# A change to a kernel

A Trainium2 kernel in raw Bass. Each change is traced through the code before it is run; then its result is given, and at the end why.

## The inputs

The reference program's inputs, by name, type and shape:

~~~text
x: float32 [1250, 768]
src: int32 [41250]
dst: int32 [41250]
L0_gnn_Wsrc: float32 [2, 768, 768]
L0_gnn_bsrc: float32 [2, 768]
L0_gnn_Wdst: float32 [2, 768, 768]
L0_gnn_bdst: float32 [2, 768]
L0_gnn_attn: float32 [2, 8, 96]
L0_gnn_ln_w: float32 [2, 768]
L0_gnn_ln_b: float32 [2, 768]
L0_gnn_on_w: float32 [768]
L0_gnn_on_b: float32 [768]
L0_mix_W_qkv: float32 [768, 2304]
L0_mix_b_qkv: float32 [2304]
L0_mix_W_out: float32 [768, 768]
L0_mix_b_out: float32 [768]
L0_ffn_in_weight: float32 [384, 768]
L0_ffn_in_bias: float32 [384]
L0_ffn_out_weight: float32 [384, 768]
~~~

## The kernel

This version passes the check below. Parts that the changes do not touch are left out, as marked.

~~~python
from contextlib import ExitStack, contextmanager
import concourse.bass as bass
from concourse import mybir
F32, BF16, I32 = mybir.dt.float32, mybir.dt.bfloat16, mybir.dt.int32
ALU, ACT, AX = mybir.AluOpType, mybir.ActivationFunctionType, mybir.AxisListType
P = 128
N, D, E = 1250, 768, 41250
LAYERS, H = 2, 8
HD = D // H
NT = -(-N // P)
FULL = N // P
LAST = N - FULL * P
KC = D // P
HALF = D // 2
HK = P // H
HW = HD + 1
QUAD = 4
HX = HD + QUAD
TX = H * HX
HM = 4
HH = H // HM
# ... lines 22 to 25 left out
S = 32
QS = P // S
QS_BITS = 2
NS = NT * QS
# ... lines 30 to 36 left out
BANK = 512
FAR = 1e30
TINY = 1e-30
SLOPE = 0.2
# ... lines 41 to 49 left out
class Link:
    def __init__(self, engine, sem, at=0):
        self.engine, self.sem, self.at = engine, sem, at
    def __call__(self, instruction):
        self.at = self.at + 1
        instruction.then_inc(self.sem, 1)
        self.engine.wait_ge(self.sem, self.at)
def allocator(nc, ctx):
    def sb(name, shape, dtype=F32):
        return ctx.enter_context(nc.sbuf_tensor(name, shape, dtype))
    return sb
# ... lines 61 to 63 left out
        sems = [ctx.enter_context(nc.semaphore(name)) for name in names]
# ... lines 65 to 67 left out
            def _(sp):
                for s in sems:
                    sp.sem_clear(s)
def rows_of(ap, t):
    return ap[:, bass.ds(t, 1), :].rearrange("p o d -> p (o d)")
# ... lines 73 to 77 left out
    def __init__(self, sb, name, sems, count=NT):
        self.count = count
        self.stats = sb(name + "_stats", [P, 2 * count, 6])
        self.mean = sb(name + "_mean", [P, count])
        self.dev = sb(name + "_dev", [P, count, 4])
        self.var = sb(name + "_var", [P, count])
        self.rstd = sb(name + "_rstd", [P, count])
        self.work = sb(name + "_work", [P, count])
        self.stats_done, self.order, self.applied = sems
    @classmethod
    def names(cls, name):
        return [f"{name}_{s}" for s in cls.SIGNALS]
    def vector(self, dve, data, gain=None, offset=None):
        with dve.Fori(0, NT) as t:
            for half in range(2):
                dve.bn_stats(rows_of(self.stats, t * 2 + half),
                             rows_of(data[:, :, half * HALF:(half + 1) * HALF], t)).then_inc(self.stats_done, 1)
        dve.wait_ge(self.stats_done, 2 * NT)
        self.scales(Link(dve, self.order))
        self.apply(dve, data, gain, offset)
# ... lines 98 to 100 left out
        means, spreads = groups[:, :, :, 1], groups[:, :, :, 2]
# ... lines 102 to 111 left out
        for _ in range(ROOT_STEPS):
# ... lines 113 to 130 left out
def sort_edges(src, dst, nc, iota_p, src_pad, dst_pad, unsorted, src_raw, dst_raw, **_):
    C = RAW // ME
    with nc.If(nc.values_load(unsorted[0:1, 0:1], min_val=0, max_val=E) > 0):
        with ExitStack() as ctx:
# ... lines 135 to 144 left out
            ps = ctx.enter_context(nc.psum_tensor("so_ps", [P, G], F32))
# ... lines 146 to 186 left out
                def _(act):
                    with act.Fori(0, C) as c:
                        act.wait_ge(placed, c + 1)
                        act.wait_ge(place_seen, c + 1)
                        act.activation(place[:], ps[:], ACT.Copy).then_inc(place_ready, 1)
# ... lines 192 to 235 left out
        at = j * NM
# ... lines 237 to 246 left out
        ident=sb("ident", [P, P]),
# ... lines 248 to 250 left out
        nodes=sb("nodes", [P, NT, D]),
# ... lines 252 to 271 left out
        x_mix=dram("x_mix", [P, NT * D]),
    )
def by_head(ap):
    return ap.rearrange("p (g h r) -> p h g r", h=H, r=QUAD)
# ... lines 276 to 280 left out
JOINED, ALONE = ((0, 1), (2, 3)), (4, 5)
# ... lines 282 to 285 left out
def places_of(nc, engine, places, m, macros, count=NS):
# ... lines 287 to 296 left out
def attend(layer, sums, table, attn, local_rows, global_rows, run_flags, src_index, dst_local, first_dst, still_first, block_of, sum_of,
           iota_row, node_of, ident, head_mask, head_rows, quarter_mask, dst_rows, sems, nc, **_):
    with ExitStack() as ctx:
        def sb(name, shape, dtype=F32):
            return ctx.enter_context(nc.sbuf_tensor(f"{name}_{layer}", shape, dtype))
        def psum(name):
            return ctx.enter_context(nc.psum_tensor(f"{name}_{layer}", [P, BANK], F32))
# ... lines 304 to 316 left out
        spread = sb("at_spread", [P, G, H, S])
# ... lines 318 to 320 left out
        scaled = [spread[:].rearrange("p j h d -> p (j h d)")[:, k * HW:(k + 1) * HW] for k in range(HH)]
        turned = [psum(f"at_turned{c}") for c in range(BANKS)]
        heads = psum("at_heads")
        back = psum("at_back")
        total = [psum(f"at_total{b}") for b in range(2)]
# ... lines 326 to 333 left out
        def part(j):
            return total[j // 2][:, j % 2 * HH * HX:(j % 2 + 1) * HH * HX].rearrange("p (k d) -> p k d", k=HH)
        with nc.Block() as block:
# ... lines 337 to 389 left out
                def bend(m, b, c, first=False):
                    if not first:
                        act.wait_ge(heads_done, m)
                    act.wait_ge(turned_done, m * KC + (c + 1))
                    act.activation(relu[c][:], turned[chunk(b, c)][:], ACT.Relu, scale=attn_size[:, c:c + 1]).then_inc(bent, 1)
# ... lines 395 to 516 left out
            def _(dve):
# ... lines 518 to 623 left out
                step(dve.tensor_tensor(apart[:], known[:], first_max[:], ALU.subtract))
# ... lines 625 to 627 left out
                dve.wait_ge(added, NM * ADDS + ADDS)
                at = places_of(nc, mybir.EngineType.DVE, block_of, 0, 1)
                for j in range(1, G):
                    spare = sums[:, NS + j - 1, :].rearrange("p (k d) -> p k d", k=HH)
                    into = sums[:, bass.ds(at[j], 1), :].rearrange("p o (k d) -> p (o k) d", k=HH)
                    for k in range(HH):
                        dve.tensor_scalar(scaled[k], spare[:, k], merge[:, j, 0, k:k + 1], None, ALU.mult).then_inc(firsts, 1)
                    dve.wait_ge(firsts, step.at + HH)
                    for k in range(HH):
# ... lines 637 to 706 stand in the diff
def load_and_mix(x, src, dst, W_qkv, b_qkv, nodes_t, kv, wq, q_bias, wq_loaded, q_bias_loaded, nc, nodes, ident, iota_p, node_of, iota_row,
                 row_valid, head_mask, head_rows, quarter_mask, src_pad, dst_pad, unsorted, **_):
    with ExitStack() as ctx:
        sb = allocator(nc, ctx)
        w = [sb(f"mx_w{s}", [P, KC, D]) for s in range(2)]
# ... lines 712 to 714 left out
        head_of = sb("mx_head_of", [P, HM])
        zeros = sb("mx_zeros", [1, ME], I32)
        here_i, next_i = sb("mx_here_i", [EP, ER], I32), sb("mx_next_i", [EP, ER], I32)
        here, after, falls = sb("mx_here", [EP, ER]), sb("mx_after", [EP, ER]), sb("mx_falls", [EP, ER])
        count, ones = sb("mx_count", [EP, 1]), sb("mx_ones", [EP, P])
        shift = sb("mx_shift", [P, NT])
        turned = ctx.enter_context(nc.psum_tensor("mx_turned", [P, 2 * BANK], F32))
        key_ps = ctx.enter_context(nc.psum_tensor("mx_key_ps", [P, 2, BANK], F32))
        value_ps = ctx.enter_context(nc.psum_tensor("mx_value_ps", [P, 2, BANK], F32))
        kv_ps = ctx.enter_context(nc.psum_tensor("mx_kv_ps", [P, 2, BANK], F32))
# ... lines 725 to 733 left out
        norms = [Norm(sb, f"mx_norm{g}", (stats_done, order, None), n) for g, (_, n) in enumerate(PARTS)]
        with nc.Block() as block:
            @block.sync
            def _(sp):
                def load_x(g):
                    first, last = PARTS[g][0], min(sum(PARTS[g]), FULL)
# ... lines 740 to 773 left out
                def normalize(g):
                    first, n = PARTS[g]
                    act.wait_ge(scaled, g + 1)
                    for t in range(first, first + n):
                        act.activation(nodes[:, t, :], nodes[:, t, :], ACT.Identity, bias=shift[:, t:t + 1],
                                       scale=norms[g].rstd[:, t - first:t - first + 1]).then_inc(node_ready, 1)
                def copy_turned(t):
                    act.wait_ge(turned_done, t + 1)
                    act.activation(nodes_t[:, :, t * P:(t + 1) * P], turned[:, 0:D].rearrange("p (c n) -> p c n", c=KC), ACT.Copy).then_inc(turned_copied, 1)
# ... lines 783 to 805 left out
                def turn(t):
                    pe.wait_ge(node_ready, t + 1)
                    if t:
                        pe.wait_ge(turned_copied, t)
                    for c in range(KC):
                        last = pe.transpose(turned[:, c * P:(c + 1) * P], nodes[:, t, c * P:(c + 1) * P], ident[:])
                    last.then_inc(turned_done, 1)
# ... lines 813 to 925 left out
def mix_queries(W_qkv, nodes_t, kv, mixed_t, wq, q_bias, wq_loaded, q_bias_loaded, out_loads, nc, **_):
    with ExitStack() as ctx:
        sb = allocator(nc, ctx)
# ... lines 929 to 931 left out
        q_ps, num_ps, den_ps = ([ctx.enter_context(nc.psum_tensor(f"mx_{s}_ps{b}", [P, BANK], F32)) for b in range(2)]
                                for s in ("q", "num", "den"))
        zeroed, pair_ready, q_done, q_low, q_exp, q_ready, weighed, q_taken, out_taken, order = ctx.enter_context(signals(nc, ["mx2_" + s for s in (
            "zeroed", "pair_ready", "q_done", "q_low", "q_exp", "q_ready", "weighed", "q_taken", "out_taken", "order")]))
# ... lines 936 to 939 left out
            def _(sp):
                for f in range(2, PAIRS):
                    sp.wait_ge(q_done, (f - 1) * CH)
                    sp.dma_start(wq[f % 2][:], W_qkv[:, f * P:(f + 1) * P].rearrange("(c p) n -> p c n", p=P)).then_inc(wq_loaded[f % 2], 16)
                    if f == 2:
                        for to, what, loaded in out_loads:
                            sp.dma_start(to, what).then_inc(loaded, 16)
# ... lines 947 to 969 left out
            def _(act):
                for k in range(STEPS):
                    size = CUTS[k % CH][1]
                    act.wait_ge(q_low, k + 1)
                    act.activation(low[k % 2][:, 0:size], low[k % 2][:, 0:size], ACT.Exp).then_inc(q_exp, 1)
# ... lines 975 to 1009 left out
def mix_out_and_index(x, dst, w_out, out_bias, offset, out_loaded, mixed_t, total, x_mix, nc, ident, iota_p, node_of, iota_row, src_index,
                      dst_local, first_dst, still_first, block_of, sum_of, src_pad, dst_pad, local_rows, global_rows, run_flags, block_list, **_):
    with ExitStack() as ctx:
        sb = allocator(nc, ctx)
        part = [sb(f"mx_part{b}", [P, KC, P]) for b in range(2)]
        before = sb("ix_before", [1, 1])
        dst_i, dst_f, junk = sb("ix_dst_i", [EP, ER], I32), sb("ix_dst_f", [EP, ER]), sb("ix_junk", [EP, ER])
        count, ones = sb("ix_count", [EP, NS]), sb("ix_ones", [EP, P])
        start = sb("ix_start", [P, NS + 1])
        first = sb("ix_first", [P, NS + 1])
# ... lines 1020 to 1023 left out
        blk, blk_i, shift = sb("ix_blk", [P, COLS]), sb("ix_blk_i", [P, COLS], I32), sb("ix_shift", [P, COLS])
# ... lines 1025 to 1031 left out
        row, same, near, diff = (sb("ix_" + s, [1, NM, G]) for s in ("row", "same", "near", "diff"))
        spare = sb("ix_spare", [1, G])
        runs = sb("ix_runs", [P, COLS, 2, P], BF16)
        ps = ctx.enter_context(nc.psum_tensor("ix_ps", [P, 3, BANK], F32))
        out_ps = [ctx.enter_context(nc.psum_tensor(f"mx_out_ps{b}", [P, 2, BANK], F32)) for b in range(2)]
        part_ready, done, added, summed_up, kept, zeroed = ctx.enter_context(signals(nc, ["mx3_" + s for s in (
            "part_ready", "done", "added", "summed_up", "kept", "zeroed")]))
# ... lines 1039 to 1072 left out
            def _(pool):
                pool.memset(before[:], -2.0).then_inc(before_made, 1)
                pool.wait_ge(base_made, 1)
                for c in range(COLS):
                    for k, pad in enumerate((src_pad, dst_pad)):
                        pool.indirect_dma_start(rows_i[:, c, k, :], None, pad.rearrange("(e o) -> e o", o=1),
                                                bass.IndirectOffsetOnAxis(base_i[:, c:c + 1], 0)).then_inc(gathered, 16)
# ... lines 1080 to 1255 left out
def mix(x, src, dst, W_qkv, b_qkv, W_out, b_out, on_b, k):
    nc = k["nc"]
    with ExitStack() as ctx:
        sb = allocator(nc, ctx)
# ... lines 1260 to 1266 left out
        w_out, out_bias, offset = sb("mx_wo", [P, KC, D]), sb("mx_bo", [P, D]), sb("mx_offset", [P, D])
# ... lines 1268 to 1271 left out
        total = nodes_t[:].rearrange("p c n -> p (c n)").rearrange("p (t d) -> p t d", t=NT)
        mix_out_and_index(x, dst, w_out, out_bias, offset, out_loaded, mixed_t, total, **k)
class RowNorm:
    def __init__(self, sb, name, count):
        self.count = count
        self.total, self.centre, self.spread, self.var, self.rstd, self.work = (
            sb(f"{name}_{s}", [P, count]) for s in ("total", "centre", "spread", "var", "rstd", "work"))
    def scales(self, step):
        dve = step.engine
        step(dve.tensor_scalar(self.var[:], self.spread[:], 1.0 / D, LN_EPS, ALU.mult, ALU.add))
        step(dve.tensor_scalar(self.work[:].bitcast(I32), self.var[:].bitcast(I32), 1, None, ALU.arith_shift_right))
        step(dve.tensor_scalar(self.rstd[:].bitcast(I32), self.work[:].bitcast(I32), -1.0, ROOT_SEED, ALU.mult, ALU.add))
        for _ in range(ROOT_STEPS):
            step(dve.tensor_tensor(self.work[:], self.rstd[:], self.rstd[:], ALU.mult))
# ... lines 1286 to 1299 stand in the diff
             "loaded", "moved", "order", "averaged", "below", "exp_done", "lifted", "settled", "centred", "squared", "shrunk", "finished"))
    def load(self, sp):
        sp.dma_start(self.gain[:], self.ln_w[self.layer:self.layer + 1, :].broadcast_to([P, D])).then_inc(self.loaded, 16)
        sp.dma_start(self.offset[:], self.ln_b[self.layer:self.layer + 1, :].broadcast_to([P, D])).then_inc(self.loaded, 16)
    def move(self, pe, t):
        if t:
            pe.wait_ge(self.averaged, t)
        for k in range(HH):
            for m in range(HM):
                for q in range(QS):
                    last = pe.matmul(self.moved_ps[q * S:(q + 1) * S, k, m * HW:(m + 1) * HW], self.ident[:, m * S:(m + 1) * S],
                                     self.sums[:, q * NT + t, k * HW:(k + 1) * HW], start=True, stop=True)
        last.then_inc(self.moved, 1)
    def heads(self, ap):
        return ap.rearrange("p (k m d) -> p k m d", k=HH, m=HM)
    def take(self, step, t):
# ... lines 1316 to 1319 left out
        inverse = self.inverse[:].rearrange("p (k m) -> p k m", k=HH)
        step(dve.tensor_scalar(inverse, self.moved_ps[:, :, HD:HM * HW:HW], TINY, None, ALU.max))
        step(dve.reciprocal(inverse, inverse))
        if t > 1:
            dve.wait_ge(self.below, t - 1)
            dve.wait_ge(self.lifted, t - 1)
        dve.tensor_tensor(self.heads(self.mean[t % 2][:]), self.moved_ps[:, :, 0:HM * HW].rearrange("p k (m d) -> p k m d", m=HM)[:, :, :, 0:HD],
                          inverse.unsqueeze(3).broadcast_to([P, HH, HM, HD]), ALU.mult).then_inc(self.averaged, 1)
    def bend(self, act, t):
        act.wait_ge(self.averaged, t + 1)
        if t > 1:
            act.wait_ge(self.settled, t - 1)
        act.activation(self.bent[t % 2][:], self.mean[t % 2][:], ACT.Relu, scale=-1.0).then_inc(self.below, 1)
        act.wait_ge(self.below, t + 1)
        act.activation(self.bent[t % 2][:], self.bent[t % 2][:], ACT.Exp, scale=-1.0).then_inc(self.exp_done, 1)
    def lift(self, dve, t):
# ... lines 1336 to 1342 stand in the diff
        norm, i = self.norm_of(t)
        dve.wait_ge(self.exp_done, t + 1)
        dve.wait_ge(self.lifted, t + 1)
        dve.scalar_tensor_tensor(self.nodes[:, t, :], self.bent[t % 2][:], -1.0, self.nodes[:, t, :], ALU.add, ALU.add,
                                 accum_out=norm.total[:, i:i + 1]).then_inc(self.settled, 1)
        dve.wait_ge(self.settled, t + 1)
        dve.tensor_scalar(norm.centre[:, i:i + 1], norm.total[:, i:i + 1], -1.0 / D, None, ALU.mult).then_inc(self.centred, 1)
    def square(self, act, t):
        norm, i = self.norm_of(t)
        act.wait_ge(self.centred, t + 1)
        if t:
            act.wait_ge(self.squared, t)
        act.activation(self.junk[:], self.nodes[:, t, :], ACT.Square, bias=norm.centre[:, i:i + 1], accum_out=norm.spread[:, i:i + 1]).then_inc(self.squared, 1)
    def shrink(self, dve, t):
        norm, i = self.norm_of(t)
        dve.scalar_tensor_tensor(self.nodes[:, t, :], self.nodes[:, t, :], norm.centre[:, i:i + 1], self.gain[:], ALU.add, ALU.mult).then_inc(self.shrunk, 1)
    def close(self, dve, t, total=None):
        norm, i = self.norm_of(t)
# ... lines 1361 to 1368 stand in the diff
            if t + 1 < first + n:
                self.take(step, t + 1)
            self.add(dve, t)
            if t + 1 < first + n:
# ... lines 1373 to 1382 stand in the diff
        self.norms[g].scales(step)
        self.shrink(dve, first)
# ... lines 1385 to 1391 stand in the diff
        name = f"pr{layer}"
        room = sums[:].rearrange("p s d -> p (s d)")[:, 0:KC * D]
        w_src, bias = sb(name + "_w_src", [P, KC, D])[:], [sb(f"{name}_b{s}", [P, D]) for s in range(2)]
        if layer:
            w_dst, kept = room.rearrange("p (c n) -> p c n", c=KC), None
            node_t = [sb(f"{name}_node_t{b}", [P, KC, P])[:] for b in range(2)]
        else:
            w_dst, kept = sb(name + "_w_dst", [P, KC, D])[:], sums[:].rearrange("p s d -> p (s d)")[:, 0:NT * D]
            node_t = [kept[:, t * D:(t + 1) * D].rearrange("p (c n) -> p c n", c=KC) for t in range(NT)]
        attn_lin, prod = sb(name + "_attn_lin", [P, D]), sb(name + "_prod", [P, D])
        src_row = [sb(f"{name}_src_row{b}", [P, TX]) for b in range(2)]
        dst_row = sb(name + "_dst_row", [P, D])
        parts = [sb(f"{name}_parts{b}", [P, SPLIT, D], BF16) for b in range(2)]
        turned = ctx.enter_context(nc.psum_tensor(name + "_turned", [P, 2 * BANK], F32))
        ps = [ctx.enter_context(nc.psum_tensor(f"{name}_ps{b}", [P, 2, BANK], F32)) for b in range(2)]
        moved_ps = ctx.enter_context(nc.psum_tensor(name + "_moved_ps", [P, 2, BANK], F32))
        (src_w_loaded, dst_w_loaded, attn_loaded, attn_ready, bias_loaded, turned_done, node_t_ready, product_done, product_taken, row_ready, order,
         split_ready, split_done, ones_made) = (nc.alloc_semaphore(f"{name}_{s}") for s in (
# ... lines 1410 to 1416 stand in the diff
        with nc.Block() as block:
            @block.gpsimd
            def _(pool):
                for signal in worn:
                    pool.sem_clear(signal)
            @block.sync
            def _(sp):
                def load_w(into, w, loaded):
                    sp.dma_start(into, w[layer].rearrange("(c p) n -> p c n", p=P)).then_inc(loaded, 16)
# ... lines 1426 to 1450 left out
                for b in range(2):
                    sp.wait_ge(row_stored[b], 16 * NT // 2)
                    sp.wait_ge(parts_moved[b], MOVES * NT // 2)
            @block.scalar
            def _(act):
                def copy_turned(i):
                    act.wait_ge(turned_done, i + 1)
                    if i >= len(node_t):
                        act.wait_ge(product_done, i - len(node_t) + 1)
                    act.activation(buffer(i), turned[:, 0:D].rearrange("p (c n) -> p c n", c=KC), ACT.Copy).then_inc(node_t_ready, 1)
                def split(t):
                    if t > 1:
                        act.wait_ge(parts_moved[t % 2], MOVES * (t // 2))
# ... lines 1464 to 1471 stand in the diff
                        for t in range(first, first + n):
                            if t + 1 < first + n:
                                settle.bend(act, t + 1)
                            settle.square(act, t)
# ... lines 1476 to 1486 stand in the diff
                    if settle and t + 1 < NT:
                        copy_turned(NT + t + 1)
                    split(t)
            @block.tensor
            def _(pe):
                def turn(i):
                    t = i % NT
                    if settle and i < NT:
                        pe.wait_ge(settle.finished, t + 1)
                    if i:
                        pe.wait_ge(node_t_ready, i)
                    for c in range(KC):
                        last = pe.transpose(turned[:, c * P:(c + 1) * P], nodes[:, t, c * P:(c + 1) * P], ident[:])
                    last.then_inc(turned_done, 1)
                def product(i, w, moving=None):
# ... lines 1502 to 1505 left out
                    for half in range(2):
                        if half and moving is not None:
                            settle.move(pe, moving)
                        for c in range(KC):
                            last = pe.matmul(ps[i % 2][:, half, 0:HALF], buffer(i)[:, c, :], w[:, c, half * HALF:(half + 1) * HALF],
# ... lines 1511 to 1529 left out
            def _(dve):
# ... lines 1531 to 1538 left out
                def source(t):
                    row = src_row[t % 2]
# ... lines 1541 to 1557 left out
                if settle:
                    settle.part(settling, 0)
                    dve.wait_ge(bias_loaded, 32)
                    dve.wait_ge(attn_ready, 1)
                    settle.part(settling, 1, {4: lambda: source(0), 5: lambda: source(1)})
                    source(2)
                    settle.part(settling, 2, {7: lambda: source(3), 8: lambda: source(4)})
                    for t in range(5, NT):
                        source(t)
                else:
                    dve.wait_ge(bias_loaded, 32)
                    dve.wait_ge(attn_ready, 1)
                    for t in range(NT):
# ... lines 1571 to 1577 stand in the diff
        y = sb("fi_y", [P, NT, D])
        w_in_rows = sb("fi_w_in_rows", [P, HC, D])
        w_in = sb("fi_w_in", [P, KC, HID])
# ... lines 1581 to 1610 stand in the diff
                    sp.dma_start(out[t * P:t * P + n, :], y[0:n, t, :]).then_inc(stored, 16)
# ... lines 1612 to 1623 stand in the diff
                        act.wait_ge(hidden_done, t - 1)
                    act.activation(node_t[t % 2][:], turned[:, 0:D].rearrange("p (c n) -> p c n", c=KC), ACT.Copy).then_inc(node_t_ready, 1)
                def gelu(t):
                    act.wait_ge(hidden_done, t + 1)
                    if t > 1:
# ... lines 1629 to 1650 stand in the diff
                    pe.wait_ge(node_ready, t + 1)
                    if t:
                        pe.wait_ge(node_t_ready, t)
                    for c in range(KC):
                        last = pe.transpose(turned[:, c * P:(c + 1) * P], nodes[:, t, c * P:(c + 1) * P], ident[:])
                    last.then_inc(turned_done, 1)
                def hide(t):
                    pe.wait_ge(node_t_ready, t + 1)
                    if t > 1:
                        pe.wait_ge(hidden_ready, HC * (t - 1))
                    for n in range(HC):
                        for c in range(KC):
                            last = pe.matmul(hidden_ps[t % 2][:, n * P:(n + 1) * P], w_in[:, c, n * P:(n + 1) * P], node_t[t % 2][:, c, :],
                                             start=c == 0, stop=c == KC - 1)
# ... lines 1665 to 1677 stand in the diff
                        pe.wait_ge(w_ready, c)
# ... lines 1679 to 1738 stand in the diff
    with ExitStack() as ctx:
        k = persistent(nc, allocator(nc, ctx))
        mix(x, src, dst, W_qkv, b_qkv, W_out, b_out, on_b, k)
        sums = allocator(nc, ctx)("sums", [P, NS + G - 1, HH * HW])
        sems = attend_signals(nc)
        with ExitStack() as inner:
            dst_rows = inner.enter_context(nc.sbuf_tensor("dst_rows", [SP_ROWS, NS, D], BF16, side="right"))
# ... lines 1746 to 1753 stand in the diff
        + ['L0_ffn_' + n for n in ('in_weight', 'in_bias', 'out_weight')])
def kernel(**inputs):
    import numpy as _np
    import concourse.bacc as _bacc
    from concourse import mybir as _mybir
# ... lines 1759 to 1769 left out
~~~

## The check

Each version is built for the chip and then run in the instruction-level simulator with its race detector on. The run must end, and the outputs must be finite and agree with the reference within bounds. A version can fail by a data race, a semaphore race, a deadlock, NaN or inf, wrong values, a read of memory that it has not written, or a refusal by the build. The simulator fills memory that was never written with NaN and refuses most reads of bytes that still belong to an earlier tile. The race detector takes semaphore waits and drains, with what follows from them, as order. Queue order serves between TensorE's matmuls and transposes, except in the row-tile case below; on another engine it does not order a compute instruction's write after an earlier compute instruction's read, whatever the distance. It also counts as data races, when nothing orders them, two engines on one PSUM bank and 32-partition quadrant, reads included; two matmuls from different row tiles of one tiling mode into one bank and quadrant; and two Pool instructions in which different Q7 cores both read or both write the same 16 partitions, the cores being counted from each operand's start partition. A wait on an engine's compute instruction covers its earlier compute instructions. Most reads of SBUF or PSUM bytes last written under another tensor's name are refused, padding included.

## Change 1, to the kernel above

~~~diff
--- before.py
+++ after.py
@@ -637,70 +637,6 @@
                         dve.scalar_tensor_tensor(into[:, k], into[:, k], merge[:, j, 1, k:k + 1], scaled[k], ALU.mult, ALU.add).then_inc(firsts, 1)
                     step.at += 2 * HH
                     dve.wait_ge(firsts, step.at)
-def end_layer(layer, sums, ln_w, ln_b, sems, nc, nodes, **_):
-    with ExitStack() as ctx:
-        sb = allocator(nc, ctx)
-        norm = Norm(sb, "norm1", [nc.alloc_semaphore(s) for s in Norm.names("norm1")])
-        gain, offset = sb("el_gain", [P, D]), sb("el_offset", [P, D])
-        bend = [sb(f"el_bend{b}", [P, NT // 2 * HH, HD]) for b in range(2)]
-        moved = sb("el_moved", [P, NT, D])
-        inverse = sb("el_inverse", [P, NS * HH])
-        loaded, order, mean_ready, below, exp_done, elu_done, first_moved, last_moved, added = names = [nc.alloc_semaphore("el_" + s) for s in (
-            "loaded", "order", "mean_ready", "below", "exp_done", "elu_done", "first_moved", "last_moved", "added")]
-        sems += [*names, norm.stats_done, norm.order, norm.applied]
-        UNITS, PART = 2 * QS, NT // 2
-        MOVES = HM * 16
-        heads = moved[:].rearrange("p t (g m d) -> p (t g) m d", g=HH, m=HM)
-        means = sums[:].rearrange("p s (g d) -> p (s g) d", g=HH)
-        def rows_at(u):
-            at = (u % QS * NT + u // QS * PART) * HH
-            return slice(at, at + PART * HH)
-        with nc.Block() as block:
-            @block.sync
-            def _(sp):
-                sp.dma_start(gain[:], ln_w[layer:layer + 1, :].broadcast_to([P, D])).then_inc(loaded, 16)
-                sp.dma_start(offset[:], ln_b[layer:layer + 1, :].broadcast_to([P, D])).then_inc(loaded, 16)
-                for u in range(UNITS):
-                    q, at = u % QS, u // QS * PART * HH
-                    sp.wait_ge(elu_done, u + 3)
-                    for m in range(HM):
-                        sp.dma_start(heads[q * S:(q + 1) * S, at:at + PART * HH, m, :],
-                                     means[m * S:(m + 1) * S, rows_at(u), 0:HD]).then_inc(first_moved if u < QS else last_moved, 16)
-            @block.scalar
-            def _(act):
-                for u in range(UNITS):
-                    act.wait_ge(mean_ready, u + 1)
-                    act.wait_ge(elu_done, u + 1)
-                    act.activation(bend[u % 2][:], means[:, rows_at(u), 0:HD], ACT.Relu, scale=-1.0).then_inc(below, 1)
-                    act.wait_ge(below, u + 1)
-                    act.activation(bend[u % 2][:], bend[u % 2][:], ACT.Exp, scale=-1.0).then_inc(exp_done, 1)
-            @block.vector
-            def _(dve):
-                step = Link(dve, order)
-                step(dve.tensor_scalar(inverse[:], means[:, 0:NS * HH, HD], TINY, None, ALU.max))
-                step(dve.reciprocal(inverse[:], inverse[:]))
-                def average(u):
-                    features = means[:, rows_at(u), 0:HD]
-                    dve.tensor_tensor(features, features, inverse[:, rows_at(u)].unsqueeze(2)
-                                      .broadcast_to([P, PART * HH, HD]), ALU.mult).then_inc(mean_ready, 1)
-                def elu(u):
-                    features = means[:, rows_at(u), 0:HD]
-                    dve.wait_ge(exp_done, u + 1)
-                    dve.scalar_tensor_tensor(features, features, 0.0, bend[u % 2][:], ALU.max, ALU.add).then_inc(elu_done, 1)
-                dve.sem_inc(elu_done, 2)
-                average(0)
-                average(1)
-                for u in range(UNITS):
-                    if u + 2 < UNITS:
-                        average(u + 2)
-                    elu(u)
-                for part, part_moved in enumerate((first_moved, last_moved)):
-                    dve.wait_ge(part_moved, QS * MOVES)
-                    with dve.Fori(part * PART, (part + 1) * PART) as t:
-                        dve.scalar_tensor_tensor(rows_of(nodes, t), rows_of(moved, t), -1.0, rows_of(nodes, t), ALU.add, ALU.add).then_inc(added, 1)
-                dve.wait_ge(loaded, 32)
-                dve.wait_ge(added, NT)
-                norm.vector(dve, nodes, gain, offset)
 PARTS = ((0, 3), (3, 3), (6, 4))
 W_KV = 2 * D
 CUTS = [(at, min(BANK, NT * P - at)) for at in range(0, NT * P, BANK)]
@@ -1286,14 +1222,15 @@
             step(dve.scalar_tensor_tensor(self.work[:], self.work[:], -0.5, self.var[:], ALU.mult, ALU.mult))
             step(dve.scalar_tensor_tensor(self.rstd[:], self.work[:], 1.5, self.rstd[:], ALU.add, ALU.mult))
 class Settle:
-    def __init__(self, nc, sb, psum, name, layer, sums, nodes, ident, ln_w, ln_b):
+    def __init__(self, nc, sb, psum, name, layer, sums, nodes, ident, ln_w, ln_b, parts):
+        self.parts = parts
         self.layer, self.sums, self.nodes, self.ident, self.ln_w, self.ln_b = layer, sums, nodes, ident, ln_w, ln_b
         self.gain, self.offset = sb(name + "_gain", [P, D]), sb(name + "_offset", [P, D])
         self.mean = [sb(f"{name}_mean{b}", [P, D]) for b in range(2)]
         self.bent = [sb(f"{name}_bent{b}", [P, D]) for b in range(2)]
         self.junk = sb(name + "_junk", [P, D])
         self.inverse = sb(name + "_inverse", [P, H])
-        self.norms = [RowNorm(sb, f"{name}_norm{g}", n) for g, (_, n) in enumerate(PARTS)]
+        self.norms = [RowNorm(sb, f"{name}_norm{g}", n) for g, (_, n) in enumerate(parts)]
         self.moved_ps = psum
         (self.loaded, self.moved, self.order, self.averaged, self.below, self.exp_done, self.lifted, self.settled, self.centred, self.squared,
          self.shrunk, self.finished) = (nc.alloc_semaphore(f"{name}_{s}") for s in (
@@ -1336,7 +1273,7 @@
         dve.wait_ge(self.averaged, t + 1)
         dve.scalar_tensor_tensor(self.nodes[:, t, :], self.mean[t % 2][:], 0.0, self.nodes[:, t, :], ALU.max, ALU.add).then_inc(self.lifted, 1)
     def norm_of(self, t):
-        for g, (first, n) in enumerate(PARTS):
+        for g, (first, n) in enumerate(self.parts):
             if first <= t < first + n:
                 return self.norms[g], t - first
     def add(self, dve, t):
@@ -1361,8 +1298,8 @@
         dve.wait_ge(self.shrunk, t + 1)
         dve.scalar_tensor_tensor(self.nodes[:, t, :], self.nodes[:, t, :], norm.rstd[:, i:i + 1], self.offset[:], ALU.mult, ALU.add,
                                  accum_out=total).then_inc(self.finished, 1)
-    def part(self, step, g, behind=None, totals=None):
-        dve, (first, n) = step.engine, PARTS[g]
+    def part(self, step, g, behind=None, closed=None, totals=None):
+        dve, (first, n) = step.engine, self.parts[g]
         self.take(step, first)
         self.lift(dve, first)
         for t in range(first, first + n):
@@ -1373,10 +1310,10 @@
                 self.lift(dve, t + 1)
             if behind and t in behind:
                 behind[t]()
-        self.normalize(step, g, totals)
-    def normalize(self, step, g, totals=None):
+        self.normalize(step, g, closed, totals)
+    def normalize(self, step, g, closed=None, totals=None):
         dve = step.engine
-        first, n = PARTS[g]
+        first, n = self.parts[g]
         if g == 0:
             dve.wait_ge(self.loaded, 32)
         dve.wait_ge(self.squared, first + n)
@@ -1385,7 +1322,11 @@
         for t in range(first, first + n):
             if t + 1 < first + n:
                 self.shrink(dve, t + 1)
-            self.close(dve, t, None if totals is None else totals[g][:, t - first:t - first + 1])
+            self.close(dve, t, None if totals is None else totals[:, t - first:t - first + 1])
+            if closed and t > first:
+                closed(t - 1)
+        if closed:
+            closed(first + n - 1)
 def turnover(layer, Wsrc, bsrc, Wdst, bdst, attn, ln_w, ln_b, sums, dst_rows, worn, nc, ident, nodes, table, **_):
     with ExitStack() as ctx:
         sb = allocator(nc, ctx)
@@ -1410,7 +1351,7 @@
              "src_w_loaded", "dst_w_loaded", "attn_loaded", "attn_ready", "bias_loaded", "turned_done", "node_t_ready", "product_done",
              "product_taken", "row_ready", "order", "split_ready", "split_done", "ones_made"))
         row_stored, parts_moved = ([nc.alloc_semaphore(f"{name}_{s}{b}") for b in range(2)] for s in ("row_stored", "parts_moved"))
-        settle = Settle(nc, sb, moved_ps, f"se{layer}", layer - 1, sums, nodes, ident, ln_w, ln_b) if layer else None
+        settle = Settle(nc, sb, moved_ps, f"se{layer}", layer - 1, sums, nodes, ident, ln_w, ln_b, PARTS) if layer else None
         MOVES = SPLIT * QS * 16
         def buffer(i):
             return node_t[i % len(node_t)]
@@ -1464,8 +1405,9 @@
                     for s in range(SPLIT):
                         act.wait_ge(split_ready, SPLIT * t + s + 1)
                         act.activation(parts[t % 2][:, s, :], dst_row[:], ACT.Copy).then_inc(split_done, 1)
-                act.wait_ge(attn_loaded, 16)
-                act.activation(by_head(attn_lin[:]), dst_row[:].rearrange("p (h g r) -> p h g r", h=H, r=QUAD), ACT.Copy, scale=SLOPE).then_inc(attn_ready, 1)
+                def scale_attn():
+                    act.wait_ge(attn_loaded, 16)
+                    act.activation(by_head(attn_lin[:]), dst_row[:].rearrange("p (h g r) -> p h g r", h=H, r=QUAD), ACT.Copy, scale=SLOPE).then_inc(attn_ready, 1)
                 if settle:
                     for g, (first, n) in enumerate(PARTS):
                         settle.bend(act, first)
@@ -1476,11 +1418,14 @@
                             if g and t == first:
                                 copy_turned(first - 1)
                         copy_turned(first)
+                        if g == 0:
+                            scale_attn()
                         if g < 2:
                             copy_turned(first + 1)
                     for t in range(PARTS[2][0] + 1, NT + 1):
                         copy_turned(t)
                 else:
+                    scale_attn()
                     for t in range(NT):
                         copy_turned(t)
                 for t in range(NT):
@@ -1571,7 +1516,8 @@
                         source(t)
                 for t in range(NT):
                     destination(t)
-def finish(on_w, in_weight, in_bias, out_weight, out, nc, ident, nodes, x_mix, **_):
+LAST_PARTS = ((0, 3), (3, 3), (6, 2), (8, 2))
+def finish(on_w, in_weight, in_bias, out_weight, out, ln_w, ln_b, sums, nc, ident, nodes, x_mix, **_):
     with ExitStack() as ctx:
         sb = allocator(nc, ctx)
         gain = sb("fi_gain", [P, D])
@@ -1581,30 +1527,42 @@
         w_out = sb("fi_w_out", [P, HC, D])
         bias = sb("fi_bias", [P, HC])
         shift = sb("fi_shift", [P, NT])
+        junk = [sb(f"fi_junk{b}", [P, D]) for b in range(2)]
         node_t = [sb(f"fi_node_t{b}", [P, KC, P]) for b in range(2)]
         hidden = [sb(f"fi_hidden{b}", [P, HC, P]) for b in range(2)]
         turned = ctx.enter_context(nc.psum_tensor("fi_turned", [P, 2 * BANK], F32))
         hidden_ps = [ctx.enter_context(nc.psum_tensor(f"fi_hidden_ps{b}", [P, BANK], F32)) for b in range(2)]
-        out_ps = [ctx.enter_context(nc.psum_tensor(f"fi_out_ps{b}", [P, 2, BANK], F32)) for b in range(2)]
-        (gain_loaded, w_in_loaded, w_out_loaded, w_turned, w_ready, stats_done, order, applied, scaled, node_ready, turned_done, node_t_ready,
-         hidden_done, hidden_ready, out_done, added, stored) = ctx.enter_context(signals(nc, ["fi_" + s for s in (
-             "gain_loaded", "w_in_loaded", "w_out_loaded", "w_turned", "w_ready", "stats_done", "order", "applied", "scaled", "node_ready",
-             "turned_done", "node_t_ready", "hidden_done", "hidden_ready", "out_done", "added", "stored")]))
-        y_loaded = ctx.enter_context(signals(nc, [f"fi_y_loaded{g}" for g in range(len(PARTS))]))
-        norm_h, norm_y = ([Norm(sb, f"fi_{name}{g}", (stats_done, order, applied), n) for g, (_, n) in enumerate(PARTS)] for name in "hy")
+        out_ps = ctx.enter_context(nc.psum_tensor("fi_out_ps", [P, 2, BANK], F32))
+        moved_ps = ctx.enter_context(nc.psum_tensor("fi_moved_ps", [P, 2, BANK], F32))
+        (gain_loaded, w_in_loaded, w_out_loaded, w_turned, w_ready, order, h_centred, h_squared, h_shrunk, summed_up, y_centred, y_squared, scaled,
+         node_ready, turned_done, node_t_ready, hidden_done, hidden_ready, out_done, added, stored) = ctx.enter_context(signals(nc, ["fi_" + s for s in (
+             "gain_loaded", "w_in_loaded", "w_out_loaded", "w_turned", "w_ready", "order", "h_centred", "h_squared", "h_shrunk", "summed_up",
+             "y_centred", "y_squared", "scaled", "node_ready", "turned_done", "node_t_ready", "hidden_done", "hidden_ready", "out_done", "added",
+             "stored")]))
+        y_loaded = ctx.enter_context(signals(nc, [f"fi_y_loaded{g}" for g in range(len(LAST_PARTS))]))
+        norm_h, norm_y = ([RowNorm(sb, f"fi_{name}{g}", n) for g, (_, n) in enumerate(LAST_PARTS)] for name in "hy")
+        settle = Settle(nc, sb, moved_ps, "se", LAYERS - 1, sums, nodes, ident, ln_w, ln_b, LAST_PARTS)
+        def part_of(t):
+            for g, (first, n) in enumerate(LAST_PARTS):
+                if first <= t < first + n:
+                    return g, t - first
+        def column(ap, t):
+            i = part_of(t)[1]
+            return ap[:, i:i + 1]
         with nc.Block() as block:
             @block.sync
             def _(sp):
                 def load_y(g):
-                    tiles = slice(PARTS[g][0], sum(PARTS[g]))
+                    tiles = slice(LAST_PARTS[g][0], sum(LAST_PARTS[g]))
                     sp.dma_start(y[:, tiles, :], x_mix.rearrange("p (t d) -> p t d", t=NT)[:, tiles, :]).then_inc(y_loaded[g], 16)
+                sp.dma_start(w_in_rows[:], in_weight.rearrange("(c p) n -> p c n", p=P)).then_inc(w_in_loaded, 16)
+                settle.load(sp)
                 sp.dma_start(gain[:], on_w.rearrange("(o n) -> o n", o=1).broadcast_to([P, D])).then_inc(gain_loaded, 16)
                 load_y(0)
-                sp.dma_start(w_in_rows[:], in_weight.rearrange("(c p) n -> p c n", p=P)).then_inc(w_in_loaded, 16)
-                load_y(1)
                 sp.dma_start(w_out[:], out_weight.rearrange("(c p) n -> p c n", p=P)).then_inc(w_out_loaded, 16)
                 sp.dma_start(bias[:], in_bias.rearrange("(c p) -> p c", p=P), allow_slow_non_contiguous=True).then_inc(w_out_loaded, 16)
-                load_y(2)
+                for g in range(1, len(LAST_PARTS)):
+                    load_y(g)
                 for t in range(NT):
                     n = P if t < FULL else LAST
                     sp.wait_ge(added, t + 1)
@@ -1612,12 +1570,24 @@
                 sp.wait_ge(stored, 16 * NT)
             @block.scalar
             def _(act):
-                def normalize(g):
-                    first, n = PARTS[g]
+                def square_h(t):
+                    g = part_of(t)[0]
+                    act.wait_ge(h_centred, t + 1)
+                    if t:
+                        act.wait_ge(h_squared, t)
+                    act.activation(junk[0][:], nodes[:, t, :], ACT.Square, bias=column(norm_h[g].centre, t),
+                                   accum_out=column(norm_h[g].spread, t)).then_inc(h_squared, 1)
+                def square_y(t):
+                    g = part_of(t)[0]
+                    act.wait_ge(y_centred, t + 1)
+                    if t:
+                        act.wait_ge(y_squared, t)
+                    act.activation(junk[1][:], y[:, t, :], ACT.Square, bias=column(norm_y[g].centre, t),
+                                   accum_out=column(norm_y[g].spread, t)).then_inc(y_squared, 1)
+                def normalize(t):
+                    g = part_of(t)[0]
                     act.wait_ge(scaled, g + 1)
-                    for t in range(first, first + n):
-                        act.activation(nodes[:, t, :], y[:, t, :], ACT.Identity, bias=shift[:, t:t + 1],
-                                       scale=norm_y[g].rstd[:, t - first:t - first + 1]).then_inc(node_ready, 1)
+                    act.activation(nodes[:, t, :], y[:, t, :], ACT.Identity, bias=shift[:, t:t + 1], scale=column(norm_y[g].rstd, t)).then_inc(node_ready, 1)
                 def copy_turned(t):
                     act.wait_ge(turned_done, t + 1)
                     if t > 1:
@@ -1629,22 +1599,45 @@
                         act.wait_ge(out_done, t - 1)
                     for c in range(HC):
                         act.activation(hidden[t % 2][:, c, :], hidden_ps[t % 2][:, c * P:(c + 1) * P], ACT.Gelu, bias=bias[:, c:c + 1]).then_inc(hidden_ready, 1)
+                settle.bend(act, 0)
+                settle.bend(act, 1)
+                settle.square(act, 0)
                 for c in range(HC):
                     act.wait_ge(w_turned, c + 1)
                     act.activation(w_in[:, :, c * P:(c + 1) * P], turned[:, 0:D].rearrange("p (c n) -> p c n", c=KC), ACT.Copy).then_inc(w_ready, 1)
-                normalize(0)
-                copy_turned(0)
-                copy_turned(1)
-                act.wait_ge(w_out_loaded, 32)
-                gelu(0)
-                for t in range(NT):
-                    for g in range(1, len(PARTS)):
-                        if t + 2 == PARTS[g][0]:
-                            normalize(g)
-                    if t + 2 < NT:
-                        copy_turned(t + 2)
-                    if t + 1 < NT:
-                        gelu(t + 1)
+                settle.bend(act, 2)
+                settle.square(act, 1)
+                settle.square(act, 2)
+                for g, (first, n) in enumerate(LAST_PARTS):
+                    for t in range(first, first + n):
+                        square_h(t)
+                    if g:
+                        gelu(first - 1)
+                    for t in range(first, first + n):
+                        square_y(t)
+                    for t in range(first, first + n):
+                        normalize(t)
+                    copy_turned(first)
+                    if g == 0:
+                        act.wait_ge(w_out_loaded, 32)
+                    if g + 1 < len(LAST_PARTS):
+                        after, more = LAST_PARTS[g + 1]
+                        settle.bend(act, after)
+                        copy_turned(first + 1)
+                        settle.bend(act, after + 1)
+                        settle.square(act, after)
+                        gelu(first)
+                        if more > 2:
+                            settle.bend(act, after + 2)
+                        for t in range(after + 1, after + more):
+                            settle.square(act, t)
+                        if n > 2:
+                            copy_turned(first + 2)
+                            gelu(first + 1)
+                    else:
+                        copy_turned(first + 1)
+                        gelu(first)
+                        gelu(first + 1)
             @block.tensor
             def _(pe):
                 def turn(t):
@@ -1665,13 +1658,15 @@
                     last.then_inc(hidden_done, 1)
                 def put_out(t):
                     pe.wait_ge(hidden_ready, HC * (t + 1))
-                    if t > 1:
-                        pe.wait_ge(added, t - 1)
+                    if t:
+                        pe.wait_ge(added, t)
                     for half in range(2):
                         for c in range(HC):
-                            last = pe.matmul(out_ps[t % 2][:, half, 0:HALF], hidden[t % 2][:, c, :], w_out[:, c, half * HALF:(half + 1) * HALF],
+                            last = pe.matmul(out_ps[:, half, 0:HALF], hidden[t % 2][:, c, :], w_out[:, c, half * HALF:(half + 1) * HALF],
                                              start=c == 0, stop=c == HC - 1)
                     last.then_inc(out_done, 1)
+                settle.move(pe, 0)
+                settle.move(pe, 1)
                 pe.wait_ge(w_in_loaded, 16)
                 for c in range(HC):
                     if c:
@@ -1679,60 +1674,77 @@
                     for n in range(KC):
                         last = pe.transpose(turned[:, n * P:(n + 1) * P], w_in_rows[:, c, n * P:(n + 1) * P], ident[:])
                     last.then_inc(w_turned, 1)
+                    if c == 0:
+                        settle.move(pe, 2)
+                settle.move(pe, 3)
                 pe.wait_ge(w_ready, HC)
-                turn(0)
-                turn(1)
-                hide(0)
-                pe.wait_ge(w_out_loaded, 32)
-                for t in range(NT):
-                    if t + 2 < NT:
-                        turn(t + 2)
-                    if t + 1 < NT:
-                        hide(t + 1)
-                    put_out(t)
+                for g, (first, n) in enumerate(LAST_PARTS):
+                    after = sum(LAST_PARTS[g])
+                    turn(first)
+                    if after + 1 < NT:
+                        settle.move(pe, after + 1)
+                    turn(first + 1)
+                    hide(first)
+                    if after + 2 < NT:
+                        settle.move(pe, after + 2)
+                    if g == 0:
+                        pe.wait_ge(w_out_loaded, 32)
+                    for t in range(first + 1, after):
+                        if t + 1 < after:
+                            turn(t + 1)
+                        hide(t)
+                        put_out(t - 1)
+                    put_out(after - 1)
             @block.vector
             def _(dve):
-                step, seen = Link(dve, order), Link(dve, stats_done)
-                def measure(norm, data, first):
-                    for t in range(norm.count):
-                        for half in range(2):
-                            dve.bn_stats(norm.stats[:, 2 * t + half, :], data[:, first + t, half * HALF:(half + 1) * HALF]).then_inc(stats_done, 1)
-                    seen.at += 2 * norm.count
-                    dve.wait_ge(stats_done, seen.at)
-                    norm.scales(step)
-                def sum_up(g):
-                    first, n = PARTS[g]
-                    if g == 0:
-                        dve.wait_ge(gain_loaded, 16)
-                    dve.wait_ge(y_loaded[g], 16)
-                    for t in range(n):
-                        dve.scalar_tensor_tensor(nodes[:, first + t, :], nodes[:, first + t, :], norm_h[g].mean[:, t:t + 1], gain[:],
-                                                 ALU.subtract, ALU.mult).then_inc(applied, 1)
-                    for t in range(n):
-                        dve.wait_ge(applied, 2 * first + t + 1)
-                        dve.scalar_tensor_tensor(y[:, first + t, :], nodes[:, first + t, :], norm_h[g].rstd[:, t:t + 1], y[:, first + t, :],
-                                                 ALU.mult, ALU.add).then_inc(applied, 1)
-                    dve.wait_ge(applied, 2 * (first + n))
-                def scale(g):
-                    first, n = PARTS[g]
-                    measure(norm_y[g], y, first)
-                    step(dve.scalar_tensor_tensor(shift[:, first:first + n], norm_y[g].mean[:], -1.0, norm_y[g].rstd[:], ALU.mult, ALU.mult))
-                    dve.sem_inc(scaled, 1)
+                step, settling = Link(dve, order), Link(dve, settle.order)
+                def centre_h(t):
+                    g = part_of(t)[0]
+                    dve.wait_ge(settle.finished, t + 1)
+                    dve.tensor_scalar(column(norm_h[g].centre, t), column(norm_h[g].total, t), -1.0 / D, None, ALU.mult).then_inc(h_centred, 1)
+                def centre_y(t):
+                    g = part_of(t)[0]
+                    dve.wait_ge(summed_up, t + 1)
+                    dve.tensor_scalar(column(norm_y[g].centre, t), column(norm_y[g].total, t), -1.0 / D, None, ALU.mult).then_inc(y_centred, 1)
+                def shrink_h(t):
+                    g = part_of(t)[0]
+                    dve.scalar_tensor_tensor(nodes[:, t, :], nodes[:, t, :], column(norm_h[g].centre, t), gain[:], ALU.add, ALU.mult).then_inc(h_shrunk, 1)
+                def sum_up(t):
+                    g = part_of(t)[0]
+                    dve.wait_ge(h_shrunk, t + 1)
+                    dve.scalar_tensor_tensor(y[:, t, :], nodes[:, t, :], column(norm_h[g].rstd, t), y[:, t, :], ALU.mult, ALU.add,
+                                             accum_out=column(norm_y[g].total, t)).then_inc(summed_up, 1)
                 def add(t):
                     dve.wait_ge(out_done, t + 1)
                     dve.wait_ge(node_ready, t + 1)
                     row = y[:, t, :].rearrange("p (s d) -> p s d", s=2)
-                    dve.tensor_tensor(row, out_ps[t % 2][:, :, 0:HALF], row, ALU.add).then_inc(added, 1)
-                for g in range(2):
-                    measure(norm_h[g], nodes, PARTS[g][0])
-                    sum_up(g)
-                    scale(g)
-                measure(norm_h[2], nodes, PARTS[2][0])
-                add(0)
-                sum_up(2)
-                add(1)
-                scale(2)
-                for t in range(2, NT):
+                    dve.tensor_tensor(row, out_ps[:, :, 0:HALF], row, ALU.add).then_inc(added, 1)
+                for g, (first, n) in enumerate(LAST_PARTS):
+                    after = first + n
+                    before = LAST_PARTS[g - 1][0] if g else 0
+                    settle.part(settling, g, closed=centre_h, totals=norm_h[g].total)
+                    if g:
+                        add(before)
+                    if g == 0:
+                        dve.wait_ge(gain_loaded, 16)
+                    dve.wait_ge(y_loaded[g], 16)
+                    dve.wait_ge(h_squared, after)
+                    norm_h[g].scales(step)
+                    shrink_h(first)
+                    for t in range(first, after):
+                        if t + 1 < after:
+                            shrink_h(t + 1)
+                        sum_up(t)
+                        if t > first:
+                            centre_y(t - 1)
+                    centre_y(after - 1)
+                    for t in range(before + 1, first):
+                        add(t)
+                    dve.wait_ge(y_squared, after)
+                    norm_y[g].scales(step)
+                    step(dve.tensor_tensor(shift[:, first:after], norm_y[g].centre[:], norm_y[g].rstd[:], ALU.mult))
+                    dve.sem_inc(scaled, 1)
+                for t in range(LAST_PARTS[-1][0], NT):
                     add(t)
 def program(nc, x, src, dst, Wsrc, bsrc, Wdst, bdst, attn, ln_w, ln_b, on_w, on_b, W_qkv, b_qkv, W_out, b_out,
             in_weight, in_bias, out_weight, out):
@@ -1746,8 +1758,7 @@
             for layer in range(LAYERS):
                 turnover(layer, Wsrc, bsrc, Wdst, bdst, attn, ln_w, ln_b, sums, dst_rows, worn=sems[0:-UNROLL] if layer else (), **k)
                 attend(layer, sums, attn=attn, dst_rows=dst_rows, sems=sems, **k)
-        end_layer(LAYERS - 1, sums, ln_w, ln_b, [], **k)
-        finish(on_w, in_weight, in_bias, out_weight, out, **k)
+        finish(on_w, in_weight, in_bias, out_weight, out, ln_w, ln_b, sums, **k)
 _INS = (['x', 'src', 'dst']
         + ['L0_gnn_' + n for n in ('Wsrc', 'bsrc', 'Wdst', 'bdst', 'attn', 'ln_w', 'ln_b', 'on_w', 'on_b')]
         + ['L0_mix_' + n for n in ('W_qkv', 'b_qkv', 'W_out', 'b_out')]
~~~

### Trace

1. Hunks in order.
- `end_layer` is removed, with its buffers, semaphores and waits.
- `Settle` takes `parts`; `norm_of`, `part` and `normalize` use `self.parts`. A `closed` callback is added, and `totals` becomes one tensor.
- `turnover` passes `PARTS`. `act.wait_ge(attn_loaded, 16)` and the attn_lin activation move into `scale_attn()`.
- `finish` gains `LAST_PARTS = ((0, 3), (3, 3), (6, 2), (8, 2))`, `junk`, `moved_ps`, a `Settle` named "se" and RowNorms. `out_ps` goes from two pairs of banks to one pair.
- The sync queue's loads are reordered, and the y loads become four.
- The Scalar stream gets `square_h`, `square_y`, per-tile `normalize` and a new loop.
- The TensorE stream gets `settle.move` calls, a per-part loop and `put_out` with `added, t`.
- The Vector stream is rewritten around `settle.part`.
- `program` calls `finish` with `ln_w, ln_b, sums`.

2. PSUM and SBUF space. `turned` 2 banks, `hidden_ps` 2, `out_ps` 2 and `moved_ps` 2 make 8, which is all that the Trainium skill gives per partition. Before it was 2 + 2 + 4. In SBUF the new Settle holds 7 tensors of 3072 bytes (21504) and `junk` 6144. The removed `moved` was 30720, but in another scope. `dst_rows` (40 * 768 * 2 = 61440 bytes) is released before `finish`, so growth is covered by space that `turnover` and `attend` used.

3. `turnover`: can the later `scale_attn()` starve the Vector engine? It waits for `attn_ready` 1 only after `settle.part(settling, 0)`. The Scalar stream reaches `scale_attn` after `copy_turned(0)`, which needs `turned_done` 1. `turn(0)` needs `settle.finished` 1, which part 0 gives. Part 0 itself needs only the Scalar bends and squares of tiles 0 to 2, issued earlier. Part of the TensorE order is left out; nothing printed makes it wait on `attn_ready`.

4. Data chain in `finish`, tile t.
- `close` writes nodes and `total`, raising `finished`; `centre_h` waits `finished, t + 1`, raises `h_centred`, and `square_h` waits for that.
- `shrink_h` overwrites nodes only after `dve.wait_ge(h_squared, after)`.
- `sum_up` waits `h_shrunk, t + 1` and the y load; `centre_y` waits `summed_up`, and `square_y` waits `y_centred`.
- `normalize` overwrites nodes after `scaled, g + 1`, which follows `y_squared` and those sums.
- `add` rewrites y after `node_ready, t + 1`, so the Scalar read of y is over.
These places are ordered.

5. `out_ps` now has one buffer. `put_out(t)` waits `added, t`, so the Vector read of tile t-1 is complete before overwriting. `hidden[t % 2]` is guarded in `gelu` by `out_done, t - 1`, and `node_t[t % 2]` by `hidden_done, t - 1`.

6. Start of the streams. TensorE: `move(0)`, `move(1)` (averaged 1), transposes for c = 0, `move(2)` (averaged 2), the remaining c with `w_ready, c`, then `move(3)` (averaged 3). Scalar: `bend(0)`, `bend(1)`, `square(0)`, then the w_in copies. Does `square(0)` block the copies in a cycle? It needs `centred` 1 from `add(0)`, which follows `take(1)`; that needs only `move(1)`. No cycle: `take(2)` then has `move(2)`, and `bend(2)` has averaged 3.

7. g = 0 on TensorE: `after = 3`. `turn(0)`, `move(4)` (averaged 4), `turn(1)`, `hide(0)`, `move(5)` (averaged 5), then `turn(2)`, `hide(1)`, `put_out(0)`, `hide(2)`, `put_out(1)`, `put_out(2)`. On Vector, part 1 does `take(3)` from `move(3)`, so averaged becomes 4; `take(4)` and `take(5)` use moves 4 and 5. Scalar does `copy_turned(0)`, `bend(3)`, `copy_turned(1)`, `bend(4)`, `square(3)`, `gelu(0)`, `bend(5)`, `square(4)`, `square(5)`, `copy_turned(2)`, `gelu(1)`. `put_out(1)` needs added 1 from `add(0)`, which follows part 1, whose `squared` 6 is reachable. `put_out(2)` needs `gelu(2)`, in Scalar's g = 1 after `square_h(5)`, and added 2 from `add(1)`. Everything is reachable, and Vector sets `scaled` to 2.

8. g = 1 on TensorE: `after = sum((3, 3)) = 6`. The lines are `settle.move(pe, after + 1)`, so `move(7)`, and `settle.move(pe, after + 2)`, so `move(8)`. For g = 2, `after = 8` gives `move(9)`; `after + 2 = 10` is not below NT = 10. For g = 3 there is none. The moves issued are 0, 1, 2, 3, 4, 5, 7, 8, 9. Which line issues `move(6)`? The three `move` places before the loop give 0, 1, 2, 3 only, and the inner `for t in range(first + 1, after)` holds only `turn`, `hide` and `put_out`. No printed line issues it; the advance of one tile fits a part followed by two tiles, while after part 0 come three.

9. Consequence. After `scaled` 2, Vector enters `settle.part(settling, 2, ...)`, whose first act is `take(6)`. At that time `averaged` is 6 and `moved` is 6 (moves 0 to 5). TensorE runs `turn(3)`, then `move(7)`, whose `pe.wait_ge(self.averaged, t)` needs 7. The seventh increment of `averaged` comes from `take(6)`. The opening lines of `take` are left out, so its wait on `moved` is not seen. However, `moved` is incremented by each `move`, and the printed lines of `take` read `moved_ps` with no other wait for the matmuls, so a wait of `t + 1` belongs there. Then `take(6)` needs `moved` 7, which requires a seventh move, and that is `move(7)`, waiting for `take(6)`.

10. The third engine: Scalar in g = 1 gets through `copy_turned(3)` and stops at `bend(6)`, waiting for averaged 7. The sync queue waits for `added` 4: `add(3)` comes only after part 2. All four streams are stuck, whatever the timing. Were the wait on `moved` absent, `take(6)` would read tile 5's moved data, an ordering or value fault instead; that reading would also have left earlier tiles unordered.

11. Remaining places. Semaphore and tensor names "se_..." differ from "se1_...". `settling` and `step` count on separate semaphores. `ln_w` row `LAYERS - 1` is right for the last layer. The TensorE reads of `sums` start in `finish`'s own Block, after `attend`'s Block. No earlier fault shows.

12. Weighing. The count of moves is nine for ten tiles, and the missing one is tile 6. TensorE waits for an average that Vector cannot make without that move. This is certain on every schedule, and nothing found before it fails. The forecast is a hang at the third part of `finish`, between `move(7)` and `take(6)`.

Verdict before the run: it deadlocks (chance of passing: 3 in 100).

### Result

The version deadlocked.

~~~text
DeadlockException: Deadlock detected!
simulate(): machine quiescent with 40 timeline(s) still parked — deadlock:
  Core 0: DVE waits for PE, PE waits for DVE.
  The program has branches, so an instruction said to be still to come may never run.
  Core 0: DVE is stuck at I-14742 (EventSemaphore, just before kernel.py:1258): se_moved (Sem142) is 6 and must be >= 7. PE I-14108 (Matmult
~~~

## Trying a fix

Steps 8 and 9 found it: `take(6)` is DVE's wait for `se_moved` 7 at value 6, and PE, its message line cut, fits `move(7)`. A repair must issue `move(6)` once, behind `move(5)` and before `move(7)`; extending the lookahead for a three-tile next part does that.

~~~diff
--- before.py
+++ after.py
@@ -1688,4 +1688,6 @@
                     if after + 2 < NT:
                         settle.move(pe, after + 2)
+                    if g + 1 < len(LAST_PARTS) and LAST_PARTS[g + 1][1] > 2:
+                        settle.move(pe, after + 3)
                     if g == 0:
                         pe.wait_ge(w_out_loaded, 32)
~~~

The moves become 0 to 9, each once and in order. `move(6)` waits for `averaged` 6 from `take(5)`, which needs `move(5)`, `bend(3)` and `add(3)`, all reachable with only `turn(0)` and earlier TensorE work. Its overwrite of `moved_ps` follows that read. Followed through parts 2 and 3, the other waits close, with `move(9)` fed by `take(8)`. A race in code that the deadlock kept from running, or in left-out lines, remains the risk. Chance of passing: 85 in 100.

The patched version passed the check.

The run confirms that, with `move(6)` issued, the streams end and no second fault shows; the patched version was not run on a chip. It cures the fault. The forecast's "with only `turn(0)` and earlier TensorE work" is false: `take(5)` also needs `move(4)` and `move(5)`, issued after `turn(0)`. At this place `turn(2)`, `hide(1)` and `put_out(0)` also stand behind the wait for `take(5)`, an order that the fix does not need. A part of four tiles with another part behind it would again lack a move.

## Why change 1 failed

The rule that decides the case comes from the code: a wait whose increment lies behind the waiter's own dependant is never met. The pass for g = 0 issues two moves, for tiles 4 and 5. With `(3, 3)` as the next part in `LAST_PARTS`, it must also issue tile 6, since the next pass starts at `move(7)`. The Trainium skill's page on debugging hangs names unsatisfiable semaphore waits as a cause, so a chip would hang too (not run). Before the change, `end_layer` issued its DMA moves in one loop, `for u in range(UNITS):`, which left no unit out.

The trace in hindsight. The forecast was right, and by the real cause. Step 8 decided it, and its list of moves recounts. Step 9's values also recount, as does step 10: `added` is 3 after `add(2)`, so sync waits for 4 as stated.

Step 9 rested on left-out lines of `take`, inferring a wait of `t + 1` on `moved`; the message settles it. Step 3's statement that part 0 needs only the Scalar bends and squares is false: it also needs `move(0)` to `move(2)` on TensorE and, by `dve.wait_ge(self.loaded, 32)`, the loads of gain and offset. Neither is shown to depend on `attn_ready`, so its conclusion stands. Step 3 rested on a partly unseen TensorE order, and step 2 on an unsummed space. The patched version clears both under the check.

To carry over. When a loop over parts of unequal size prefetches work for the next part, list every index it issues across all parts and the lines before it, and match that list against what the consumer waits for.
